# A change to a kernel

A Trainium2 kernel in Tile. Each change is traced through the code before it is run; then its result is given, and at the end why.

## The inputs

From the reference program:

~~~python
kernel_name = 'mk_prb_d2_jaxref_r8_b16a71'
~~~

The reference program's inputs, by name, type and shape:

~~~text
L0_attn_x: float32 [16, 256, 256]
L0_attn_w_qkv: float32 [768, 256]
L0_attn_w_swiglu: float32 [2048, 256]
L0_attn_w_out: float32 [256, 1024]
L0_ffn_gate_w: float32 [256, 32]
L0_ffn_e_bias: float32 [32]
L0_ffn_Wu: float32 [32, 256, 128]
L0_ffn_Wd: float32 [32, 128, 256]
L0_ffn_Wsu: float32 [256, 512]
L0_ffn_Wsd: float32 [512, 256]
L1_attn_Wq_w: float32 [256, 256]
L1_attn_Wq_b: float32 [256]
L1_attn_Wo_w: float32 [256, 256]
L1_attn_Wo_b: float32 [256]
L1_attn_rms_w: float32 [256]
L1_ffn_gate_w: float32 [8, 256]
L1_ffn_gate_b: float32 [8]
L1_ffn_w1: bfloat16 [8, 176, 256]
L1_ffn_w2: bfloat16 [8, 256, 176]
L1_ffn_w3: bfloat16 [8, 176, 256]
L1_ffn_sw1: bfloat16 [176, 256]
L1_ffn_sw2: bfloat16 [256, 176]
L1_ffn_sw3: bfloat16 [176, 256]
~~~

## The kernel

This version passes the check below. Parts that the changes do not touch are left out, as marked.

~~~python
from contextlib import ExitStack
import concourse.bass as bass
import concourse.tile as tile
from concourse import mybir
# ... lines 5 to 10 stand in the diff
AX = mybir.AxisListType
PSUM = bass.MemoryType.PSUM
P = 128
D = 256
KC = D // P
B, S = 16, 256
T = B * S
GT = 512
NG = T // GT
TT = GT // P
F0 = 1024
NF0 = F0 // P
E0, I0 = 32, 128
NGR, TOPG, TOPK0 = 4, 2, 4
SI = 512
NSI = SI // P
H, DK = 16, 16
# ... lines 28 to 39 stand in the diff
    r = np.arange(P)
    c[:, C_ID : C_ID + P] = np.eye(P)
    c[:, C_TRI : C_TRI + P] = r[:, None] <= r[None, :]
    c[:, C_ONE : C_ONE + P] = 1.0
    c[:, C_MASK + P : C_MASK + 2 * P] = np.where(r[None, :] <= r[:, None], 0.0, NEG)
    f = np.float32
    inv = f(1.0) / np.power(f(10000.0), np.arange(0, DK, 2, dtype=f) / f(DK))
    ang = np.arange(S, dtype=f)[:, None] * inv[None, :]
    cos, sin = np.cos(ang).astype(f), np.sin(ang).astype(f)
    both = np.concatenate([cos, cos], 1).reshape(2, P, DK)
    turn = np.concatenate([-sin, sin], 1).reshape(2, P, DK)
    c[:, C_COS : C_COS + 32] = both.transpose(1, 0, 2).reshape(P, 32)
    c[:, C_SIN : C_SIN + 32] = turn.transpose(1, 0, 2).reshape(P, 32)
    c[:, C_EO] = 0.25 * ((r // DK) % 2 == 0)
    c[:, C_EO + 1] = 0.25 * ((r // DK) % 2 == 1)
# ... lines 55 to 60 stand in the diff
@with_exitstack
# ... lines 62 to 68 stand in the diff
    nc = tc.nc
    xg = x.rearrange("(g t p) d -> g p t d", p=P, t=TT)
    og = out.rearrange("(g t p) d -> g p t d", p=P, t=TT)
    def kc_rows(ap):
        return ap.rearrange("(k p) n -> p k n", p=P)
    const = ctx.enter_context(tc.tile_pool(name="const", bufs=1))
    xpool = ctx.enter_context(tc.tile_pool(name="xres", bufs=1))
    wres = ctx.enter_context(tc.tile_pool(name="wres", bufs=1))
    cst = const.tile([P, C_END], F32, name="cst")
    nc.sync.dma_start(cst, consts)
    xs = [xpool.tile([P, TT, D], F32, tag=f"x{g}", name=f"x{g}") for g in range(NG)]
    nc.sync.dma_start(xs[0], xg[0])
    ident = cst[:, C_ID : C_ID + P]
    tri = cst[:, C_TRI : C_TRI + P]
    ones = cst[:, C_ONE : C_ONE + P]
    mask = cst[:, C_MASK : C_MASK + 2 * P]
    wqkvsu_t = wres.tile([P, KC, 3 * D + SI], F32, tag="wA", name="wqkvsu")
    nc.sync.dma_start(wqkvsu_t[:, :, : 3 * D], kc_rows(w_qkv))
    g0_t = const.tile([P, KC, E0], F32, name="g0")
    nc.sync.dma_start(g0_t, kc_rows(gate0))
    eb_t = const.tile([P, E0], F32, name="eb")
    nc.sync.dma_start(eb_t, e_bias.partition_broadcast(P))
    wsw_t = wres.tile([P, KC, 2 * F0], F32, tag="wB", name="wsw")
    nc.sync.dma_start(wsw_t, kc_rows(w_sw))
    nc.sync.dma_start(wqkvsu_t[:, :, 3 * D :], kc_rows(wsu))
# ... lines 94 to 99 stand in the diff
        yi = y.bitcast(I32)
        nc.vector.tensor_scalar(yi, v.bitcast(I32), 1, None, ALU.arith_shift_right)
        nc.vector.tensor_scalar(yi, yi, -1.0, float(0x5F3759DF), ALU.mult, ALU.add)
        for _ in range(4):
            nc.vector.tensor_tensor(t, y, y, ALU.mult)
# ... lines 105 to 111 stand in the diff
            nc.vector.bn_stats(st[:, t, :], xt[:, t, :])
            nc.vector.bn_aggr(mv[:, t, :], st[:, t, :])
        var = work.tile([P, TT], F32, tag="var", name="var")
        nc.vector.tensor_scalar(var, mv[:, :, 1], LN_EPS, None, ALU.add)
        rstd = rsqrt(work, var, TT, "ln")
# ... lines 117 to 123 stand in the diff
            junk = work.tile([P, D], F32, tag="junk", name="junk")
            nc.scalar.activation(junk, xn, AF.Square, accum_out=ssq[:, t : t + 1])
            nc.gpsimd.tensor_tensor(xt[:, t, :], xt[:, t, :], xn, ALU.add)
            xns.append(xn)
        for k in range(KC):
            tp = ps.tile([P, TT, P], F32, tag="a", name="tp")
            for t in range(TT):
                nc.tensor.transpose(tp[:, t, :], xns[t][:, k * P : (k + 1) * P], ident)
            flat = tp.rearrange("p t n -> p (t n)")
            if k % 2:
                nc.scalar.copy(xnT[:, k, :], flat)
            else:
                nc.vector.tensor_copy(xnT[:, k, :], flat)
        ms = work.tile([P, TT], F32, tag="ms", name="ms")
        nc.vector.tensor_scalar(ms, ssq, 1.0 / D, RMS_EPS, ALU.mult, ALU.add)
        return rsqrt(work, ms, TT, "rms")
# ... lines 140 to 165 stand in the diff
            sb = work.tile([P, GT], F32, tag="h", name="osb", bufs=4)
            if bias is not None:
                nc.scalar.activation(sb, oT[k], AF.Identity, bias=bias[:, k : k + 1])
            elif k % 2:
                nc.scalar.copy(sb, oT[k])
            else:
                nc.vector.tensor_copy(sb, oT[k])
            sbs.append(sb)
        for j in range(TT // 2):
            tp = ps.tile([P, 2, D], F32, tag="a", name="tpo")
            for t in range(2):
                for k in range(KC):
                    c = (2 * j + t) * P
                    nc.tensor.transpose(
                        tp[:, t, k * P : (k + 1) * P], sbs[k][:, c : c + P], ident
                    )
# ... lines 182 to 201 stand in the diff
                    lg[:, t, :], lambda k: xnT[:, k, t * P : (t + 1) * P], lambda k: g0_t[:, k, :]
                )
            sc = work.tile([P, TT, E0], F32, tag="sc", name="sc")
            nc.scalar.activation(sc, lg, AF.Exp, scale=-1.0)
            nc.vector.tensor_scalar(sc, sc, 1.0, None, ALU.add)
            nc.vector.reciprocal(sc, sc)
            sfc = work.tile([P, TT, E0], F32, tag="sfc", name="sfc", bufs=1)
            nc.vector.tensor_tensor(
                sfc, sc, eb_t.unsqueeze(1).to_broadcast([P, TT, E0]), ALU.add
            )
            g8 = work.tile([P, TT * NGR, 8], F32, tag="g8", name="g8", bufs=1)
            grp = sfc.rearrange("p t (g e) -> p (t g) e", g=NGR)
            for i in range(TT * NGR):
                nc.vector.max(g8[:, i, :], grp[:, i, :])
            gs = work.tile([P, TT, NGR], F32, tag="gs", name="gs", bufs=1)
            nc.vector.tensor_tensor(
                gs.rearrange("p t g -> p (t g)"), g8[:, :, 0], g8[:, :, 1], ALU.add
            )
            four = [P, TT, NGR, NGR]
            rival = gs.unsqueeze(2).to_broadcast(four)
            own = gs.unsqueeze(3).to_broadcast(four)
            ge = work.tile(four, F32, tag="ge", name="ge", bufs=1)
            gt = work.tile(four, F32, tag="gt", name="gt", bufs=1)
            nc.vector.tensor_tensor(ge, rival, own, ALU.is_ge)
            nc.vector.tensor_tensor(gt, rival, own, ALU.is_gt)
            lt = cst[:, C_LT : C_LT + 16].unsqueeze(1).to_broadcast([P, TT, 16])
            gef, gtf = (a.rearrange("p t i j -> p t (i j)") for a in (ge, gt))
            nc.vector.tensor_tensor(gef, gef, lt, ALU.mult)
            nc.vector.tensor_tensor(gtf, gtf, gef, ALU.max)
            rank = work.tile([P, TT * NGR], F32, tag="rank", name="rank", bufs=1)
            nc.vector.tensor_reduce(
                rank, gt.rearrange("p t i j -> p (t i) j"), AX.X, ALU.add
            )
            nc.vector.tensor_scalar(rank, rank, TOPG - 0.5, None, ALU.is_lt)
            nc.vector.tensor_tensor(
# ... lines 237 to 257 stand in the diff
                for j in range(2):
                    t = 2 * b + j
                    r = rs[:, t : t + 1]
                    lhs = lambda k, t=t: xnT[:, k, t * P : (t + 1) * P]
                    qk = ps.tile([P, 2, D], F32, tag="a", name="qk")
                    matmul_k(
                        qk.rearrange("p a d -> p (a d)"), lhs, lambda k: wqkvsu_t[:, k, : 2 * D]
                    )
                    v = ps.tile([P, D], F32, tag="d", name="v", bufs=2)
                    matmul_k(v, lhs, lambda k: wqkvsu_t[:, k, 2 * D : 3 * D])
                    ssq = work.tile([P, 2], F32, tag="ssq2", name="ssq2")
                    for a in range(2):
                        junk = work.tile([P, D], F32, tag="junk", name="junk2")
                        nc.scalar.activation(
                            junk, qk[:, a, :], AF.Square, scale=r, accum_out=ssq[:, a : a + 1]
                        )
                    ms = work.tile([P, 2], F32, tag="ms2", name="ms2")
                    nc.vector.tensor_scalar(ms, ssq, 1.0 / D, RMS_EPS, ALU.mult, ALU.add)
                    rr = rsqrt(work, ms, 2, "qk")
                    nq = work.tile([P, 1], F32, tag="nq", name="nq")
                    nk = work.tile([P, 1], F32, tag="nk", name="nk")
                    nc.vector.scalar_tensor_tensor(nq, rr[:, 0:1], -1.0, r, ALU.mult, ALU.mult)
                    nc.vector.tensor_tensor(nk, rr[:, 1:2], r, ALU.mult)
# ... lines 281 to 287 stand in the diff
                    )
                    wcs.append(wc.rearrange("p a d -> p (a d)"))
                    e1s.append(e1)
                ys = []
                for j in range(2):
                    cum = ps.tile([P, 2, D], F32, tag="a", name="cum")
                    cumf = cum.rearrange("p a d -> p (a d)")
                    for i in range(j + 1):
                        nc.tensor.matmul(
                            cumf,
                            lhsT=tri if i == j else ones,
                            rhs=wcs[i],
                            start=(i == 0),
                            stop=(i == j),
                        )
                    den = work.tile([P, D], F32, tag="den", name="den", bufs=1)
                    nc.vector.scalar_tensor_tensor(
                        den, cum[:, 1, :], 1e-6, e1s[j], ALU.add, ALU.mult
                    )
                    nc.vector.reciprocal(den, den)
                    y = work.tile([P, D], F32, tag="y", name="y")
                    nc.vector.tensor_tensor(y, cum[:, 0, :], den, ALU.mult)
                    ys.append(y)
                tp = ps.tile([P, KC, S], F32, tag="a", name="tpy")
                for j in range(2):
                    for k in range(KC):
                        nc.tensor.transpose(
# ... lines 315 to 322 stand in the diff
                for k in range(KC):
                    nc.tensor.matmul(
                        oT[k],
                        lhsT=wdn_t[:, c, k * P : (k + 1) * P],
                        rhs=h,
                        start=(c == 0),
                        stop=(c == NF0 + NSI - 1),
                    )
            for f in range(NF0):
                u = ps.tile([P, GT], F32, tag="a", name="u")
                gg = ps.tile([P, GT], F32, tag="a", name="gg")
                matmul_k(
                    gg,
                    lambda k: wsw_t[:, k, F0 + f * P : F0 + (f + 1) * P],
                    lambda k: yT[:, k, :],
                )
                matmul_k(u, lambda k: wsw_t[:, k, f * P : (f + 1) * P], lambda k: yT[:, k, :])
                sg = work.tile([P, GT], F32, tag="s", name="sg", bufs=2)
                nc.scalar.activation(sg, gg, AF.Silu)
                h = work.tile([P, GT], F32, tag="h", name="h", bufs=4)
                nc.vector.tensor_tensor(h, sg, u, ALU.mult)
                down(f, h)
            for f in range(NSI):
                u = ps.tile([P, GT], F32, tag="a", name="su")
                c = 3 * D + f * P
                matmul_k(u, lambda k: wqkvsu_t[:, k, c : c + P], lambda k: xnT[:, k, :])
                down(NF0 + f, relu2(u))
            add_back(work, ps, oT, xs[g], xs[g])
        def relu2(u):
            r = work.tile([P, GT], F32, tag="s", name="r", bufs=2)
            nc.scalar.activation(r, u, AF.Relu)
# ... lines 354 to 388 stand in the diff
    nc.gpsimd.dma_start(w3_t, kc_rows(w3))
    w2_t = wres.tile([P, NF1, D], F32, tag="wA", name="w2")
    full = (NF1 - 1) * P
    nc.gpsimd.dma_start(w2_t[:, : NF1 - 1, :], kc_rows(w2[:full, :]))
    nc.gpsimd.dma_start(w2_t[: F1 - full, NF1 - 1, :], w2[full:, :])
    wq_t = const.tile([P, KC, D], F32, name="wq")
    nc.sync.dma_start(wq_t, kc_rows(wq))
    wo_t = const.tile([P, KC, D], F32, name="wo")
    nc.sync.dma_start(wo_t, kc_rows(wo))
    bq_t = const.tile([P, D], F32, name="bq")
    nc.sync.dma_start(bq_t, bq.partition_broadcast(P))
    bo_t = const.tile([P, KC], F32, name="bo")
    nc.sync.dma_start(bo_t, bo)
    rw_t = const.tile([P, KC], F32, name="rw")
    nc.sync.dma_start(rw_t, rms_w)
    g1_t = const.tile([P, KC, E1], F32, name="g1")
    nc.sync.dma_start(g1_t, kc_rows(gate1))
    gb_t = const.tile([P, E1], F32, name="gb")
    nc.sync.dma_start(gb_t, gate_b.partition_broadcast(P))
    es_t = const.tile([E1 + 1, NF1 * P], F32, name="es")
    nc.sync.dma_start(es_t, esel)
    for k in range(KC):
        nc.vector.tensor_scalar(
            wq_t[:, k, :], wq_t[:, k, :], rw_t[:, k : k + 1], None, ALU.mult
        )
    with ExitStack() as l1:
        work = l1.enter_context(tc.tile_pool(name="work1", bufs=2))
        ps = l1.enter_context(tc.tile_pool(name="ps1", bufs=3, space=PSUM))
        def route1(xnT):
            lg = ps.tile([P, TT, E1], F32, tag="a", name="lg1")
            for t in range(TT):
                matmul_k(
                    lg[:, t, :], lambda k: xnT[:, k, t * P : (t + 1) * P], lambda k: g1_t[:, k, :]
                )
            n = [P, TT, E1]
            def small(tag):
                return work.tile(n, F32, tag=tag, name=tag)
            e, u, d, l, q = (small(f"sp{i}") for i in range(5))
            nc.scalar.activation(e, lg, AF.Abs)
            nc.scalar.activation(e, e, AF.Exp, scale=-1.0)
            nc.vector.tensor_scalar(u, e, 1.0, None, ALU.add)
            nc.vector.tensor_scalar(d, u, -1.0, None, ALU.add)
            nc.vector.tensor_scalar(q, d, 0.0, None, ALU.is_equal)
            nc.scalar.activation(l, u, AF.Ln)
            nc.vector.tensor_tensor(l, l, q, ALU.add)
            nc.vector.tensor_tensor(d, d, q, ALU.add)
            nc.vector.reciprocal(d, d)
            nc.vector.tensor_tensor(l, l, d, ALU.mult)
            nc.vector.tensor_tensor(l, l, e, ALU.mult)
            sp = small("sp")
            nc.vector.scalar_tensor_tensor(sp, lg, 0.0, l, ALU.max, ALU.add)
            pos = small("pos")
            nc.vector.tensor_scalar(pos, sp, 1e-37, None, ALU.max)
            y = rsqrt(work, pos.rearrange("p t e -> p (t e)"), TT * E1, "sq")
# ... lines 443 to 449 stand in the diff
            tp = ps.tile([E1 + 1, GT], F32, tag="a", name="tpc")
            for t in range(TT):
                nc.tensor.matmul(
                    tp[:, t * P : (t + 1) * P], lhsT=cw[:, t, :], rhs=ident, start=True, stop=True
                )
            cwT = work.tile([E1 + 1, GT], F32, tag="cwT", name="cwT")
            nc.vector.tensor_copy(cwT, tp)
            return cwT
        def attend(b, xnT, rs, oT):
            qv = work.tile([P, 2, D], F32, tag="qv", name="qv")
            qr = work.tile([P, 2, D], F32, tag="qr", name="qr")
            tmp = work.tile([P, 2, D], F32, tag="tmp", name="tmp")
            pq = ps.tile([P, 2, D], F32, tag="a", name="pq")
            for j in range(2):
                t = 2 * b + j
                matmul_k(
                    pq[:, j, :], lambda k: xnT[:, k, t * P : (t + 1) * P], lambda k: wq_t[:, k, :]
                )
                nc.vector.scalar_tensor_tensor(
                    qv[:, j, :], pq[:, j, :], rs[:, t : t + 1], bq_t, ALU.mult, ALU.add
                )
                v3, r3, t3 = (a[:, j, :].rearrange("p (h d) -> p h d", d=DK) for a in (qv, qr, tmp))
                hd = DK // 2
                cos = cst[:, C_COS + j * DK : C_COS + (j + 1) * DK].unsqueeze(1)
                sin = cst[:, C_SIN + j * DK : C_SIN + (j + 1) * DK].unsqueeze(1)
                nc.gpsimd.tensor_tensor(r3, v3, cos.to_broadcast([P, H, DK]), ALU.mult)
                half = [P, H, hd]
                nc.gpsimd.tensor_tensor(
                    t3[:, :, :hd], v3[:, :, hd:], sin[:, :, :hd].to_broadcast(half), ALU.mult
                )
                nc.gpsimd.tensor_tensor(
                    t3[:, :, hd:], v3[:, :, :hd], sin[:, :, hd:].to_broadcast(half), ALU.mult
                )
                nc.gpsimd.tensor_tensor(r3, r3, t3, ALU.add)
            tp = ps.tile([P, KC, S], F32, tag="a", name="tpq")
            for j in range(2):
                for c in range(KC):
                    nc.tensor.transpose(
                        tp[:, c, j * P : (j + 1) * P], qr[:, j, c * P : (c + 1) * P], ident
                    )
            kT = work.tile([P, KC, S], F32, tag="kT", name="kT")
            nc.scalar.copy(kT, tp)
            qT = []
            for par in range(2):
                a = work.tile([P, KC, S], F32, tag=f"qT{par}", name=f"qT{par}")
                nc.vector.tensor_scalar(
                    a, tp, cst[:, C_EO + par : C_EO + par + 1], None, ALU.mult
                )
                qT.append(a)
            sums = work.tile([P, 2, H], F32, tag="sums", name="sums")
            po = ps.tile([P, 2, D], F32, tag="d", name="po", bufs=1)
            def scores(i, r, heads, dst):
                n = (i + 1) * P
                nh = len(heads)
                sp = ps.tile([P, nh, n], F32, tag="a", name="sp")
                rows = slice(32 * r, 32 * r + 32)
                for s, (c, par) in enumerate(heads):
                    nc.tensor.matmul(
                        sp[:, s, :],
                        lhsT=qT[par][rows, c, i * P : (i + 1) * P],
                        rhs=kT[rows, c, :n],
# ... lines 511 to 513 left out
                m = mask[:, 2 * P - n :].unsqueeze(1).to_broadcast([P, nh, n])
                nc.vector.tensor_tensor(dst, sp, m, ALU.add)
                nm = work.tile([P, 4], F32, tag="nm", name="nm", bufs=4)
                nc.vector.tensor_reduce(nm[:, :nh], dst, AX.X, ALU.max, negate=True)
# ... lines 518 to 526 left out
            def flip(src, which):
                tp = ps.tile([P, 4, P], F32, tag="a", name="tpp")
                for s in range(4):
                    nc.tensor.transpose(tp[:, s, :], src[:, s, :], ident)
                sb = work.tile([P, 4, P], F32, tag="pT", name="pT", bufs=4)
                if which:
                    nc.scalar.copy(sb, tp)
                else:
                    nc.vector.tensor_copy(sb, tp)
                return sb
            for r in range(4):
                heads = [(c, par) for c in range(KC) for par in range(2)]
                s0 = work.tile([P, 4, P], F32, tag="sc", name="s0", bufs=4)
# ... lines 540 to 550 left out
                for c in range(KC):
                    s1 = work.tile([P, 2, S], F32, tag="sc", name="s1", bufs=4)
# ... lines 553 to 566 left out
            nc.vector.tensor_tensor(
                o.rearrange("p a (h d) -> p (a h) d", d=DK),
                po.rearrange("p a (h d) -> p (a h) d", d=DK),
                sums.rearrange("p a h -> p (a h)").unsqueeze(2).to_broadcast([P, 2 * H, DK]),
                ALU.mult,
            )
            tp = ps.tile([P, KC, S], F32, tag="a", name="tpo2")
            for j in range(2):
                for c in range(KC):
                    nc.tensor.transpose(
                        tp[:, c, j * P : (j + 1) * P], o[:, j, c * P : (c + 1) * P], ident
                    )
            nc.scalar.copy(oT[:, :, b * S : (b + 1) * S], tp)
        def mix1(g):
            xnT = work.tile([P, KC, GT], F32, tag="xnT", name="xnT1")
            rs = norms(work, ps, xs[g], xnT)
            cwT = route1(xnT)
            aT = work.tile([P, KC, GT], F32, tag="aT", name="aT")
            for b in range(GT // S):
                attend(b, xnT, rs, aT)
            return xnT, cwT, aT
        def experts1(g, xnT, cwT, aT):
            oT = [ps.tile([P, GT], F32, tag=f"o{k}", name=f"p{k}", bufs=1) for k in range(KC)]
            for c in range(NF1):
                n = min(P, F1 - c * P)
                h1 = ps.tile([P, GT], F32, tag="f", name="h1", bufs=2)
                h3 = ps.tile([P, GT], F32, tag="f", name="h3", bufs=2)
                matmul_k(
                    h1[:n], lambda k: w1_t[:, k, c * P : c * P + n], lambda k: xnT[:, k, :]
                )
                matmul_k(
                    h3[:n], lambda k: w3_t[:, k, c * P : c * P + n], lambda k: xnT[:, k, :]
                )
                cb = ps.tile([P, GT], F32, tag="f", name="cb", bufs=2)
# ... lines 601 to 603 left out
                s = work.tile([P, GT], F32, tag="s", name="s1", bufs=3)
                nc.scalar.activation(s[:n], h1[:n], AF.Silu)
                h = work.tile([P, GT], F32, tag="h", name="h1s", bufs=4)
                nc.vector.tensor_tensor(h[:n], s[:n], h3[:n], ALU.mult)
                nc.vector.tensor_tensor(h[:n], h[:n], cb[:n], ALU.mult)
# ... lines 609 to 611 left out
                        lhsT=w2_t[:n, c, k * P : (k + 1) * P],
                        rhs=h[:n],
                        start=(c == 0),
                        stop=False,
                    )
            for k in range(KC):
                for c in range(KC):
                    nc.tensor.matmul(
                        oT[k],
                        lhsT=wo_t[:, c, k * P : (k + 1) * P],
                        rhs=aT[:, c, :],
                        start=False,
                        stop=(c == KC - 1),
                    )
            res = work.tile([P, TT, D], F32, tag="res", name="res")
            add_back(work, ps, oT, xs[g], res, bias=bo_t)
            nc.sync.dma_start(og[g], res)
        nxt = mix1(0)
        for g in range(NG):
            cur = nxt
            if g + 1 < NG:
                nxt = mix1(g + 1)
            experts1(g, *cur)
def kernel(**inputs):
    import concourse.bacc as bacc
    import numpy as np
    from concourse.bass_utils import run_bass_kernel_spmd
    a = {k: np.asarray(v) for k, v in inputs.items()}
    c, sel = constants()
    w2 = np.concatenate(
        [a["L1_ffn_w2"].transpose(0, 2, 1).reshape(E1 * I1, D), a["L1_ffn_sw2"].T], 0
    )
    def up(w, sw):
        return np.concatenate([a[w].reshape(E1 * I1, D), a[sw]], 0).T
    arrays = {
        "x": a["L0_attn_x"].reshape(T, D),
        "w_qkv": a["L0_attn_w_qkv"].T,
        "w_sw": a["L0_attn_w_swiglu"].T,
# ... lines 650 to 657 stand in the diff
        "bq": a["L1_attn_Wq_b"],
        "wo": a["L1_attn_Wo_w"].T,
        "bo": a["L1_attn_Wo_b"].reshape(KC, P).T,
        "rms_w": a["L1_attn_rms_w"].reshape(KC, P).T,
        "gate1": a["L1_ffn_gate_w"].T,
        "gate_b": a["L1_ffn_gate_b"],
        "w1": up("L1_ffn_w1", "L1_ffn_sw1"),
        "w2": w2,
        "w3": up("L1_ffn_w3", "L1_ffn_sw3"),
        "consts": c,
        "esel": sel,
    }
    nc = bacc.Bacc("TRN2", target_bir_lowering=False, num_devices=1)
    sent, args = {}, []
    for name, v in arrays.items():
        v = np.ascontiguousarray(v)
        sent[f"in_{name}"] = v
        args.append(
            nc.dram_tensor(f"in_{name}", v.shape, mybir.dt.from_np(v.dtype), kind="ExternalInput").ap()
        )
    args.append(nc.dram_tensor("out", (T, D), F32, kind="ExternalOutput").ap())
    with tile.TileContext(nc) as tc:
        two_layers(tc, *args)
    r = run_bass_kernel_spmd(nc, [sent], core_ids=[0])
    return r.results[0]["out"].reshape(B, S, D)
~~~

## The check

Each version is built for the chip and then run in the instruction-level simulator with its race detector on. The run must end, and the outputs must be finite and agree with the reference within bounds. A version can fail by a data race, a semaphore race, a deadlock, NaN or inf, wrong values, a read of memory that it has not written, or a refusal by the build. The simulator fills memory that was never written with NaN and refuses most reads of bytes that still belong to an earlier tile. Tile gives a tile its slot at its first write; tiles of one tag take their slots in the order in which the code first writes them, while other ready work may be reordered; a deadlock over slots is found when the kernel is built.

## Change 1, to the kernel above

~~~diff
--- before.py
+++ after.py
@@ -5,6 +5,7 @@
 from concourse._compat import with_exitstack
 F32 = mybir.dt.float32
 I32 = mybir.dt.int32
+BF16 = mybir.dt.bfloat16
 U32 = mybir.dt.uint32
 AF = mybir.ActivationFunctionType
 ALU = mybir.AluOpType
@@ -28,12 +29,16 @@
 E1, I1, TOPK1 = 8, 176, 2
 F1 = (E1 + 1) * I1
 NF1 = -(-F1 // P)
+ET = 256
+ES = ET // P
+MT = (T * TOPK0 + E0 * (ET - 1)) // ET
 LN_EPS = 1e-5
 RMS_EPS = 1.1920929e-07
 NEG = -1e30
 C_ID, C_TRI, C_ONE, C_MASK = 0, 128, 256, 384
 C_COS, C_SIN, C_EO, C_LT, C_IOTA = 640, 672, 704, 706, 722
-C_END = 754
+C_ROW = 754
+C_END = 755
 def constants():
     import numpy as np
     c = np.zeros((P, C_END), np.float32)
@@ -55,6 +60,7 @@
     i = np.arange(NGR)
     c[:, C_LT : C_LT + 16] = (i[None, :] < i[:, None]).reshape(1, 16)
     c[:, C_IOTA : C_IOTA + 32] = np.arange(32)
+    c[:, C_ROW] = r
     sel = np.zeros((E1 + 1, NF1 * P), np.float32)
     sel[np.arange(F1) // I1, np.arange(F1)] = 1.0
     return c, sel
@@ -62,7 +68,7 @@
 def two_layers(
     ctx: ExitStack,
     tc: tile.TileContext,
-    x, w_qkv, w_sw, w_out, gate0, e_bias, wu, wd, wsu, wsd,
+    x, w_qkv, w_sw, w_out, gate0, e_bias, wud, wsu, wsd,
     wq, bq, wo, bo, rms_w, gate1, gate_b, w1, w2, w3,
     consts, esel, out,
 ):
@@ -94,6 +100,10 @@
     wdn_t = wres.tile([P, NF0 + NSI, D], F32, tag="wC", name="wdn")
     nc.sync.dma_start(wdn_t[:, :NF0, :], kc_rows(w_out))
     nc.sync.dma_start(wdn_t[:, NF0:, :], kc_rows(wsd))
+    tri_b = const.tile([P, P], BF16, name="tri_b")
+    nc.vector.tensor_copy(tri_b, tri)
+    ones_b = const.tile([P, P], BF16, name="ones_b")
+    nc.vector.tensor_copy(ones_b, ones)
     def rsqrt(pool, v, n, tag):
         y = pool.tile([P, n], F32, tag=f"{tag}y", name=f"{tag}y")
         t = pool.tile([P, n], F32, tag=f"{tag}t", name=f"{tag}t")
@@ -105,7 +115,7 @@
             nc.vector.scalar_tensor_tensor(t, t, -0.5, v, ALU.mult, ALU.mult)
             nc.vector.scalar_tensor_tensor(y, t, 1.5, y, ALU.add, ALU.mult)
         return y
-    def norms(work, ps, xt, xnT):
+    def norms(work, ps, xt, xnT, keep=None):
         st = work.tile([P, TT, 6], F32, tag="st", name="st")
         mv = work.tile([P, TT, 2], F32, tag="mv", name="mv")
         for t in range(TT):
@@ -117,7 +127,7 @@
         ssq = work.tile([P, TT], F32, tag="ssq", name="ssq")
         xns = []
         for t in range(TT):
-            xn = work.tile([P, D], F32, tag="xn", name="xn")
+            xn = keep[:, t, :] if keep is not None else work.tile([P, D], F32, tag="xn", name="xn")
             nc.vector.tensor_scalar(
                 xn, xt[:, t, :], mv[:, t, 0:1], rstd[:, t : t + 1], ALU.subtract, ALU.mult
             )
@@ -140,26 +150,30 @@
     def matmul_k(ps_ap, lhs, rhs):
         for k in range(KC):
             nc.tensor.matmul(ps_ap, lhsT=lhs(k), rhs=rhs(k), start=(k == 0), stop=(k == KC - 1))
-    def chosen(work, key, n, k, tag):
+    def one_hot(work, fi, n, k, tag):
+        oh = work.tile([P, TT * k, n], F32, tag=f"{tag}oh", name=f"{tag}oh", bufs=1)
+        nc.vector.tensor_tensor(
+            oh,
+            cst[:, C_IOTA : C_IOTA + n].unsqueeze(1).to_broadcast([P, TT * k, n]),
+            fi.unsqueeze(2).to_broadcast([P, TT * k, n]),
+            ALU.is_equal,
+        )
+        return oh
+    def chosen(work, key, n, k, tag, fi=None):
         m8 = work.tile([P, TT, 8], F32, tag=f"{tag}m8", name=f"{tag}m8")
         i8 = work.tile([P, TT, 8], U32, tag=f"{tag}i8", name=f"{tag}i8")
         for t in range(TT):
             nc.vector.max(m8[:, t, :], key[:, t, :])
             nc.vector.max_index(i8[:, t, :], m8[:, t, :], key[:, t, :])
-        fi = work.tile([P, TT, k], F32, tag=f"{tag}fi", name=f"{tag}fi")
-        nc.vector.tensor_copy(fi, i8[:, :, :k])
-        oh = work.tile([P, TT * k, n], F32, tag=f"{tag}oh", name=f"{tag}oh")
-        nc.vector.tensor_tensor(
-            oh,
-            cst[:, C_IOTA : C_IOTA + n].unsqueeze(1).to_broadcast([P, TT * k, n]),
-            fi.rearrange("p t k -> p (t k)").unsqueeze(2).to_broadcast([P, TT * k, n]),
-            ALU.is_equal,
-        )
+        if fi is None:
+            fi = work.tile([P, TT * k], F32, tag=f"{tag}fi", name=f"{tag}fi")
+        nc.vector.tensor_copy(fi.rearrange("p (t k) -> p t k", k=k), i8[:, :, :k])
+        oh = one_hot(work, fi, n, k, tag)
         sel = work.tile([P, TT, n], F32, tag=f"{tag}sel", name=f"{tag}sel")
         nc.vector.tensor_reduce(
             sel, oh.rearrange("p (t k) n -> p t n k", k=k), AX.X, ALU.add
         )
-        return sel
+        return sel, oh
     def add_back(work, ps, oT, xt, dst, bias=None):
         sbs = []
         for k in range(KC):
@@ -182,20 +196,34 @@
             s = slice(2 * j, 2 * j + 2)
             nc.vector.tensor_tensor(dst[:, s, :], xt[:, s, :], tp, ALU.add)
     with ExitStack() as l0:
-        wmoe = l0.enter_context(tc.tile_pool(name="wmoe", bufs=1))
+        keep = l0.enter_context(tc.tile_pool(name="keep", bufs=1))
         work = l0.enter_context(tc.tile_pool(name="work0", bufs=2))
         ps = l0.enter_context(tc.tile_pool(name="ps0", bufs=4, space=PSUM))
-        wu_t = wmoe.tile([P, KC, E0 * I0], F32, name="wu")
-        wd_t = wmoe.tile([P, E0, D], F32, name="wd")
-        wur, wdr = kc_rows(wu), wd.rearrange("p (e d) -> p e d", d=D)
-        for q in range(4):
-            c = slice(q * E0 * I0 // 4, (q + 1) * E0 * I0 // 4)
-            nc.sync.dma_start(wu_t[:, :, c], wur[:, :, c])
-            e = slice(q * E0 // 4, (q + 1) * E0 // 4)
-            nc.sync.dma_start(wd_t[:, e, :], wdr[:, e, :])
+        dram = l0.enter_context(tc.tile_pool(name="dram", bufs=1, space=bass.MemoryType.DRAM))
         for g in range(1, NG):
             nc.sync.dma_start(xs[g], xg[g])
-        def route0(xnT):
+        xns = [keep.tile([P, TT, D], F32, tag=f"xn{g}", name=f"xn{g}") for g in range(NG)]
+        xnTs = {}
+        firsts = keep.tile([P, NG * TT * TOPK0], F32, name="firsts")
+        ranks = keep.tile([P, NG * TT, E0], F32, name="ranks")
+        wks = keep.tile([P, NG * TT * TOPK0], F32, name="wks")
+        slots = keep.tile([P, NG * TT * TOPK0], U32, name="slots")
+        count = keep.tile([P, E0], BF16, name="count")
+        nc.vector.memset(count, 0.0)
+        eid = keep.tile([1, P], I32, name="eid")
+        x_sorted = dram.tile([MT * ET, D], F32, name="x_sorted")
+        y_sorted = dram.tile([MT * ET, D], F32, name="y_sorted")
+        xsr = x_sorted.rearrange("(m s p) d -> m p s d", p=P, s=ES)
+        ysr = y_sorted.rearrange("(m s p) d -> m p s d", p=P, s=ES)
+        zero = keep.tile([P, D], F32, name="zero")
+        nc.gpsimd.memset(zero, 0.0)
+        FILL = 10 * ES
+        zeros = x_sorted.rearrange("(r p) d -> p r d", p=P)
+        for m in range(0, MT * ES, FILL):
+            n = min(FILL, MT * ES - m)
+            nc.sync.dma_start(zeros[:, m : m + n, :], zero.unsqueeze(1).to_broadcast([P, n, D]))
+        wudr = wud.rearrange("(e p) n -> e p n", p=P)
+        def route0(g, xnT):
             lg = ps.tile([P, TT, E0], F32, tag="a", name="lg")
             for t in range(TT):
                 matmul_k(
@@ -237,21 +265,106 @@
                 grp, grp, rank.unsqueeze(2).to_broadcast([P, TT * NGR, 8]), ALU.mult
             )
             nc.vector.tensor_scalar(sfc, sfc, 0.0, None, ALU.add)
-            sel = chosen(work, sfc, E0, TOPK0, "r0")
-            nc.vector.tensor_tensor(sel, sel, sc, ALU.mult)
+            n = TT * TOPK0
+            sel, oh = chosen(work, sfc, E0, TOPK0, "r0", firsts[:, g * n : (g + 1) * n])
+            oh4 = oh.rearrange("p (t k) n -> p t k n", k=TOPK0)
+            nc.vector.tensor_tensor(
+                oh4,
+                oh4,
+                sc.unsqueeze(2).to_broadcast([P, TT, TOPK0, E0]),
+                ALU.mult,
+            )
+            wk = wks[:, g * n : (g + 1) * n]
+            nc.vector.tensor_reduce(wk, oh, AX.X, ALU.add)
+            wk3 = wk.rearrange("p (t k) -> p t k", k=TOPK0)
             ws = work.tile([P, TT], F32, tag="ws", name="ws")
-            nc.vector.tensor_reduce(ws, sel, AX.X, ALU.add)
+            nc.vector.tensor_reduce(ws, wk3, AX.X, ALU.add)
             nc.vector.tensor_scalar(ws, ws, 1e-20, None, ALU.add)
             nc.vector.reciprocal(ws, ws)
-            comb = work.tile([P, TT, E0], F32, tag="comb", name="comb")
+            nc.vector.tensor_scalar(ws, ws, 2.5, None, ALU.mult)
+            nc.vector.tensor_tensor(
+                wk3, wk3, ws.unsqueeze(2).to_broadcast([P, TT, TOPK0]), ALU.mult
+            )
+            selb = work.tile([P, TT, E0], BF16, tag="selb", name="selb")
+            nc.vector.tensor_copy(selb, sel)
+            rk = ps.tile([P, TT, E0], F32, tag="a", name="rk")
             for t in range(TT):
-                nc.vector.tensor_scalar(
-                    comb[:, t, :], sel[:, t, :], ws[:, t : t + 1], 2.5, ALU.mult, ALU.mult
-                )
-            return comb
-        def mix0(g):
-            xnT = work.tile([P, KC, GT], F32, tag="xnT", name="xnT")
-            rs = norms(work, ps, xs[g], xnT)
+                nc.tensor.matmul(rk[:, t, :], lhsT=tri_b, rhs=selb[:, t, :], start=True, stop=False)
+                nc.tensor.matmul(rk[:, t, :], lhsT=ones_b, rhs=count, start=False, stop=True)
+                nc.vector.tensor_tensor(count, count, selb[:, t, :], ALU.add)
+            nc.scalar.copy(ranks[:, g * TT : (g + 1) * TT, :], rk)
+        def place():
+            tot = ps.tile([P, E0], F32, tag="a", name="tot")
+            nc.tensor.matmul(tot, lhsT=ones_b, rhs=count, start=True, stop=True)
+            ni = work.tile([P, E0], I32, tag="ni", name="ni")
+            nc.vector.tensor_scalar(ni, tot, float(ET - 1), None, ALU.add)
+            nc.vector.tensor_scalar(ni, ni, ET.bit_length() - 1, None, ALU.arith_shift_right)
+            tiles = work.tile([P, E0], F32, tag="tiles", name="tiles", bufs=1)
+            nc.vector.tensor_copy(tiles, ni)
+            end = tiles
+            step = 1
+            while step < E0:
+                nxt = work.tile([P, E0], F32, tag="end", name="end")
+                nc.vector.tensor_copy(nxt[:, :step], end[:, :step])
+                nc.vector.tensor_tensor(
+                    nxt[:, step:], end[:, step:], end[:, : E0 - step], ALU.add
+                )
+                end = nxt
+                step *= 2
+            base = work.tile([P, E0], F32, tag="base", name="base", bufs=1)
+            nc.vector.tensor_tensor(base, end, tiles, ALU.subtract)
+            nc.vector.tensor_scalar(base, base, float(ET), -1.0, ALU.mult, ALU.add)
+            past = work.tile([P, E0], F32, tag="past", name="past", bufs=1)
+            nc.vector.tensor_scalar(
+                past, end, cst[:, C_ROW : C_ROW + 1], None, ALU.is_le
+            )
+            ecol = work.tile([P, 1], F32, tag="ecol", name="ecol", bufs=1)
+            nc.vector.tensor_reduce(ecol, past, AX.X, ALU.add)
+            nc.vector.tensor_scalar(ecol, ecol, float(E0 - 1), None, ALU.min)
+            erow = ps.tile([1, P], F32, tag="a", name="erow")
+            nc.tensor.matmul(erow, lhsT=ecol, rhs=ident, start=True, stop=True)
+            nc.vector.tensor_copy(eid, erow)
+            n = TT * TOPK0
+            for g in range(NG):
+                oh = one_hot(work, firsts[:, g * n : (g + 1) * n], E0, TOPK0, "r0")
+                at = work.tile([P, TT, E0], F32, tag="at", name="at")
+                nc.vector.tensor_tensor(
+                    at,
+                    ranks[:, g * TT : (g + 1) * TT, :],
+                    base.unsqueeze(1).to_broadcast([P, TT, E0]),
+                    ALU.add,
+                )
+                oh4 = oh.rearrange("p (t k) n -> p t k n", k=TOPK0)
+                nc.vector.tensor_tensor(
+                    oh4,
+                    oh4,
+                    at.unsqueeze(2).to_broadcast([P, TT, TOPK0, E0]),
+                    ALU.mult,
+                )
+                row = work.tile([P, TT * TOPK0], F32, tag="row", name="row")
+                nc.vector.tensor_reduce(row, oh, AX.X, ALU.add)
+                nc.vector.tensor_copy(slots[:, g * n : (g + 1) * n], row)
+                for t in range(TT):
+                    for k in range(TOPK0):
+                        c = g * n + t * TOPK0 + k
+                        ins = nc.gpsimd.indirect_dma_start(
+                            out=x_sorted,
+                            out_offset=bass.IndirectOffsetOnAxis(ap=slots[:, c : c + 1], axis=0),
+                            in_=xns[g][:, t, :],
+                            in_offset=None,
+                        ).ins
+                        if scattered:
+                            tc.declare_no_dep(ins, group="rows", reason="rows are distinct")
+                        tc.add_to_no_dep_group("rows", ins)
+                        scattered.append(ins)
+        scattered, loads = [], []
+        def prep0(g):
+            xnTs[g] = keep.tile([P, KC, GT], F32, tag="xnT", name="xnT", bufs=5)
+            rs = norms(work, ps, xs[g], xnTs[g], keep=xns[g])
+            route0(g, xnTs[g])
+            return rs
+        def mix0(g, rs):
+            xnT = xnTs[g]
             yT = work.tile([P, KC, GT], F32, tag="yT", name="yT", bufs=1)
             for b in range(GT // S):
                 wcs, e1s = [], []
@@ -281,7 +394,7 @@
                     e1 = work.tile([P, D], F32, tag="e1", name="e1")
                     nc.scalar.activation(e1, qk[:, 0, :], AF.Exp, scale=nq)
                     nc.gpsimd.tensor_scalar(e1, e1, 1.0, None, ALU.add)
-                    wc = work.tile([P, 2, D], F32, tag="wc", name="wc", bufs=3)
+                    wc = work.tile([P, 2, D], F32, tag="wc", name="wc", bufs=2)
                     nc.scalar.activation(wc[:, 1, :], qk[:, 1, :], AF.Exp, scale=nk)
                     nc.vector.scalar_tensor_tensor(
                         wc[:, 0, :], v, r, wc[:, 1, :], ALU.mult, ALU.mult
@@ -315,8 +428,7 @@
                             tp[:, k, j * P : (j + 1) * P], ys[j][:, k * P : (k + 1) * P], ident
                         )
                 nc.scalar.copy(yT[:, :, b * S : (b + 1) * S], tp)
-            comb = route0(xnT)
-            return xnT, yT, comb
+            return yT
         def dense0(g, xnT, yT):
             oT = [ps.tile([P, GT], F32, tag=f"o{k}", name=f"o{k}", bufs=1) for k in range(KC)]
             def down(c, h):
@@ -354,35 +466,80 @@
             a = work.tile([P, GT], F32, tag="h", name="a", bufs=4)
             nc.scalar.activation(a, r, AF.Square)
             return a
-        def experts0(g, xnT, comb):
-            for e in range(E0):
-                u = ps.tile([P, GT], F32, tag="a", name="eu")
-                matmul_k(
-                    u, lambda k: wu_t[:, k, e * I0 : (e + 1) * I0], lambda k: xnT[:, k, :]
-                )
-                a = relu2(u)
-                for j in range(TT // 2):
-                    o = ps.tile([P, 2, D], F32, tag="d", name="ed", bufs=2)
-                    for i in range(2):
-                        t = 2 * j + i
-                        nc.tensor.matmul(
-                            o[:, i, :],
-                            lhsT=a[:, t * P : (t + 1) * P],
-                            rhs=wd_t[:, e, :],
-                            start=True,
-                            stop=True,
-                        )
-                        xt = xs[g][:, t, :]
-                        nc.vector.scalar_tensor_tensor(
-                            xt, o[:, i, :], comb[:, t, e : e + 1], xt, ALU.mult, ALU.add
-                        )
-        nxt = mix0(0)
+        def expert_tile(m):
+            xr = work.tile([P, ES, D], F32, tag="xr", name="xr", bufs=2)
+            load = nc.sync.dma_start(xr, xsr[m]).ins
+            for ins in scattered if m == 0 else []:
+                tc.add_manual_dep(
+                    load,
+                    ins.name,
+                    mybir.DependencyInfo(mybir.DependencyClass.Sync, mybir.DependencyReason.DATA),
+                    reason="the rows have landed",
+                )
+            w = work.tile([P, 2 * I0 + D], F32, tag="w", name="w", bufs=2)
+            with tc.issue_after(loads[-1] if loads else load):
+                v = nc.sync.value_load(eid[0:1, m : m + 1], min_val=0, max_val=E0 - 1)
+            loads.append(nc.sync.dma_start(w, wudr[v]).ins)
+            tp = ps.tile([P, KC, ET], F32, tag="a", name="tpx")
+            for k in range(KC):
+                for i in range(ES):
+                    nc.tensor.transpose(
+                        tp[:, k, i * P : (i + 1) * P], xr[:, i, k * P : (k + 1) * P], ident
+                    )
+            xT = work.tile([P, KC, ET], F32, tag="xT", name="xT")
+            nc.vector.tensor_copy(xT, tp)
+            u = ps.tile([P, ET], F32, tag="d", name="eu", bufs=2)
+            matmul_k(u, lambda k: w[:, k * I0 : (k + 1) * I0], lambda k: xT[:, k, :])
+            r = work.tile([P, ET], F32, tag="er", name="er")
+            nc.scalar.activation(r, u, AF.Relu)
+            a = work.tile([P, ET], F32, tag="ea", name="ea")
+            nc.gpsimd.tensor_tensor(a, r, r, ALU.mult)
+            o = ps.tile([P, ES, D], F32, tag="a", name="ed")
+            for i in range(ES):
+                nc.tensor.matmul(
+                    o[:, i, :],
+                    lhsT=a[:, i * P : (i + 1) * P],
+                    rhs=w[:, 2 * I0 :],
+                    start=True,
+                    stop=True,
+                )
+            y = work.tile([P, ES, D], F32, tag="ey", name="ey")
+            nc.scalar.copy(y, o)
+            nc.sync.dma_start(ysr[m], y)
+        def combine(g):
+            n = TT * TOPK0
+            for t in range(TT):
+                for k in range(TOPK0):
+                    c = g * n + t * TOPK0 + k
+                    y = work.tile([P, D], F32, tag="yk", name="yk", bufs=3)
+                    nc.gpsimd.indirect_dma_start(
+                        out=y,
+                        out_offset=None,
+                        in_=y_sorted,
+                        in_offset=bass.IndirectOffsetOnAxis(ap=slots[:, c : c + 1], axis=0),
+                    )
+                    xt = xs[g][:, t, :]
+                    nc.vector.scalar_tensor_tensor(
+                        xt, y, wks[:, c : c + 1], xt, ALU.mult, ALU.add
+                    )
+        done, rss = 0, []
         for g in range(NG):
-            xnT, yT, comb = nxt
-            dense0(g, xnT, yT)
+            while len(rss) < min(NG, 2 * g + 3):
+                rss.append(prep0(len(rss)))
+            if g == 0:
+                yT = mix0(0, rss[0])
+            if len(rss) == NG and not scattered:
+                place()
+            dense0(g, xnTs[g], yT)
             if g + 1 < NG:
-                nxt = mix0(g + 1)
-            experts0(g, xnT, comb)
+                yT = mix0(g + 1, rss[g + 1])
+            if g >= NG // 2:
+                upto = MT * (g - NG // 2 + 1) // (NG - NG // 2)
+                while done < upto:
+                    expert_tile(done)
+                    done += 1
+        for g in range(NG):
+            combine(g)
     w1_t = wres.tile([P, KC, F1], F32, tag="wB", name="w1")
     nc.gpsimd.dma_start(w1_t, kc_rows(w1))
     w3_t = wres.tile([P, KC, F1], F32, tag="wC", name="w3")
@@ -443,7 +600,7 @@
             nc.vector.tensor_tensor(sp, sp, y.rearrange("p (t e) -> p t e", e=E1), ALU.mult)
             key = small("key")
             nc.vector.tensor_tensor(key, sp, gb_t.unsqueeze(1).to_broadcast(n), ALU.add)
-            sel = chosen(work, key, E1, TOPK1, "r1")
+            sel, _ = chosen(work, key, E1, TOPK1, "r1")
             cw = work.tile([P, TT, E1 + 1], F32, tag="cw", name="cw")
             nc.vector.memset(cw, 1.0)
             nc.vector.tensor_tensor(cw[:, :, :E1], sel, sp, ALU.mult)
@@ -650,8 +807,13 @@
         "w_out": a["L0_attn_w_out"].T,
         "gate0": a["L0_ffn_gate_w"],
         "e_bias": a["L0_ffn_e_bias"],
-        "wu": a["L0_ffn_Wu"].transpose(1, 0, 2).reshape(D, E0 * I0),
-        "wd": a["L0_ffn_Wd"].transpose(1, 0, 2).reshape(I0, E0 * D),
+        "wud": np.concatenate(
+            [
+                a["L0_ffn_Wu"].reshape(E0, KC, P, I0).transpose(0, 2, 1, 3).reshape(E0, P, KC * I0),
+                a["L0_ffn_Wd"],
+            ],
+            2,
+        ).reshape(E0 * P, KC * I0 + D),
         "wsu": a["L0_ffn_Wsu"],
         "wsd": a["L0_ffn_Wsd"],
         "wq": a["L1_attn_Wq_w"].T,
~~~

### Trace

1. Hunks in order.
- `BF16`; `ET = 256`, `ES = 2`, `MT = (16384 + 32*255)//256 = 95`; `C_ROW = 754`, `C_END = 755`; `c[:, C_ROW] = r`.
- `wud` replaces `wu`, `wd`; const tiles `tri_b`, `ones_b` in bf16.
- `norms` writes `xn` into `keep`; `one_hot` is split out, `oh` has `bufs=1`; `chosen` returns `sel, oh`.
- Pool `wmoe` goes; pools `keep` and `dram` come, with `xns`, `firsts`, `ranks`, `wks`, `slots`, `count`, `eid`, `zero`, `x_sorted`, `y_sorted` and zero-fill DMAs.
- `route0` writes `wks` and `count`, and `ranks` through PSUM `rk`; `place` forms slots and scatters; `prep0` takes tag `xnT` with `bufs=5`.
- `wc` goes from 3 to 2 buffers; `mix0` returns `yT`.
- `expert_tile`, `combine` and a new main loop; `route1` unpacks a pair; the host packs `wud`.

2. Main loop and tag `xnT`, five slots. g=0: prep 0,1,2, mix0(0), dense0(0), mix0(1); three slots, tile 0 ends. g=1: prep 3,4; tiles 1 to 4 live; dense0(1) ends tile 1. g=2: prep 5,6; tiles 2 to 6, five live. dense0(2) ends tile 2. g=3: prep 7; tiles 3 to 7, five live; then `place()`. Does a sixth ever wait on later code? Tile 5 needs tile 0's readers, tile 6 tile 1's, tile 7 tile 2's, all written earlier. Five is enough.

3. `wc` with `bufs=2`: each `b` writes two tiles, both read by the `cum` matmuls of the same `b`. The next pair waits on those matmuls only. `oh` with `bufs=1`: in layer 0 its last reader is the `tensor_reduce` into `wk` or `row`, before the next `one_hot`. Tag `end`: each step reads one tile and writes the next, two live. PSUM in `ps0`: tag a 4 banks, d 2, o0 and o1 2, total 8; `tpx` and `ed` are 512 fp32, one bank each. No cycle appears.

4. SBUF bytes per partition during layer 0.
- const: `cst` 3020, `g0` 256, `eb` 128, `tri_b`/`ones_b` 512, plus `wq`, `wo`, `bq`, `es` and the small ones about 11900 if counted from the start: about 15.5 KiB.
- `xres` 32 KiB. `wres`: wA max(10240, 13·1024=13312), wB 16384, wC max(12288, 2·1584·4=12672): 41.4 KiB.
- `keep`: `xns` 32 KiB, `xnT` 20 KiB, `ranks` 4 KiB, `zero` 1 KiB, four of 0.5 KiB, `count`: about 59.1 KiB.
- `work0` in KiB: junk 2, h 8, s 4, yT 4, e1 2, wc 4, den 1, y 2, xr 4, w 4, xT 4, er 2, ea 2, ey 4, yk 3, oh 2, sc 1, sfc 0.5, g8 0.5, ge/gt 0.5, sel 1, selb 0.5, at 1, small tags about 3: about 60.
The sum is about 208 KiB by this rough count, against the roughly 208 KiB that the Trainium skill, SBUF — State Buffer, gives as usable. In bytes: const 3040+256+128+512+2048+2048+1024+32+32+64+32+6656 = 15872; xres 32768; wres 42368; keep 32768+20480+4096+1024+2048+64 = 60480; work0 large tags 52·1024 = 53248 (through oh), mid tags 5120. Subtotal 209856. Small tags at 32-byte padding, two buffers: norms about 850, m8/i8 512, gs, rank, ws 200, qk scalars 400, place 900: about 2900. Total about 212750 against about 208 KiB. The margin is smaller than the error of this count; padding and the exact limit are not printed. The point stays open as a possible refusal. The passing version held 15360+32768+42368+65536 plus its work pool, so it was of the same order.

5. Ranks. `rk[:, t, :]`: `tri_b` with `start=True` gives the inclusive count within the tile; `ones_b` times `count` adds earlier tiles. The four `t` share one bank; each group ends before the next start, and a start clears bits, not data (the Trainium skill, PSUM — Partial Sum Buffer). `count` per partition reaches at most 32, exact in bf16. Is a bf16 accumulation refused? `tensor_tensor(count, count, selb, add)` is an elementwise add, not a reduce; the Trainium skill does not say that it is barred, so a small risk stays.

6. `place`. `ni = tot + 255` is an exact integer; `256.bit_length() - 1 = 8`; the shift gives ceil(tot/256). The doubling prefix with steps 1,2,4,8,16 gives inclusive `end`. `base = (end - tiles)*256 - 1`; with inclusive rank ≥ 1 the first slot is start·256. Largest slot < 95·256 = 24320 rows, exact in fp32, cast to U32. Four distinct experts per token and distinct ranks make rows unique. `past` on partition m counts experts with `end <= m`, which is tile m's expert, capped at 31; empty experts are skipped. `erow` transposes through `ident`; `eid` holds 128 entries, m ≤ 94.

7. Scatter ordering. Each scatter reads a `slots` column and `xns[g][:, t, :]`, and writes `x_sorted` after the zero fills (190 row blocks, nine of 20 and one of 10). `declare_no_dep(ins, group="rows")` drops edges only among scatters. Could the first scatter stand for the zero-fill order of later ones? The first scatter is not exempt, later ones drop only group edges; whether Tile still links them to the fills depends on its access history, not printed. Do loads of `xsr[m]` wait for every scatter? For m=0, `add_manual_dep(load, ins.name, Sync)` covers all 128, if the argument order makes `load` the waiter; the reason string says so. For m ≥ 1 there is no manual edge. Those loads issue from `nc.sync` and the weight chain uses `issue_after`, but `xr` load 1 has a free slot (`bufs=2`) and could be placed before load 0. It then relies on the tracked read-after-write on `x_sorted`. If only the last scatter is remembered, the order of this load after the earlier ones is left open here, unless load 0's wait on the same sequencer precedes. Both loads become ready no earlier than that last scatter, which Pool issues last, so load 0 is likely first by priority. A race is possible, not shown.

8. Experts. `upto` runs 23, 47, 71, 95 for g = 4 to 7, after `place` at g=3. `wudr[v]` is [128, 512]: columns k·128 hold Wu rows k·128+p, matching `xT[:, k, :]`; columns 256 on hold Wd row p. `u` is [I0, 256], `a = relu²` on gpsimd reads SBUF only. Padding rows are zeros and stay finite. All 95 tiles of `y_sorted` are written, so the gathers in `combine` read written rows.

9. Values. `xns` holds the `xn` whose transpose fed the old experts; `norms` adds into `xt`, leaving `xn` intact. `wk` = score of each pick, scaled by 2.5/sum, as `comb` was. `combine` adds after all `dense0`. Four `xn` views no longer rotate through a tag. `expert_tile` is defined before the loop runs, and `scattered` before `place` is called.

10. Weighing. No fault certain on every schedule was found; indices, slots and arithmetic agree. Open risks, in the order met: an SBUF total at the limit (step 4), the bf16 add, then the scatter-to-load order. The riskiest access is the `xsr[m]` load, closed by the `add_manual_dep` on load 0 and the sync queue behind it. The version is expected to pass, with refusal for space the likeliest alternative.

Verdict before the run: it passes the check (chance of passing: 57 in 100).

### Result

The version passed the check.

## Why change 1 passed

A near version produced NaN or inf:

~~~text
NonfiniteError: x_sorted_124 has 16384 nan elements, 25%
~~~

From that version to this one:

~~~diff
--- before.py
+++ after.py
@@ -216,4 +216,11 @@
         xsr = x_sorted.rearrange("(m s p) d -> m p s d", p=P, s=ES)
         ysr = y_sorted.rearrange("(m s p) d -> m p s d", p=P, s=ES)
+        zero = keep.tile([P, D], F32, name="zero")
+        nc.gpsimd.memset(zero, 0.0)
+        FILL = 10 * ES
+        zeros = x_sorted.rearrange("(r p) d -> p r d", p=P)
+        for m in range(0, MT * ES, FILL):
+            n = min(FILL, MT * ES - m)
+            nc.sync.dma_start(zeros[:, m : m + n, :], zero.unsqueeze(1).to_broadcast([P, n, D]))
         wudr = wud.rearrange("(e p) n -> e p n", p=P)
         def route0(g, xnT):
@@ -505,5 +512,5 @@
                 for k in range(TOPK0):
                     c = g * n + t * TOPK0 + k
-                    y = work.tile([P, D], F32, tag="yk", name="yk", bufs=4)
+                    y = work.tile([P, D], F32, tag="yk", name="yk", bufs=3)
                     nc.gpsimd.indirect_dma_start(
                         out=y,
~~~

The exposed place is the load `nc.sync.dma_start(xr, xsr[m])`, which reads all 256 rows of a tile of `x_sorted`. The tensor has 95·256 = 24320 rows, and the 128 scatters write only 128·128 = 16384 of them. The other 7936 rows are padding: `base` starts each expert on a multiple of `ET`, and tiles past the last expert are loaded too. The lines that keep it right are `nc.gpsimd.memset(zero, 0.0)` and the fill loop into `zeros[:, m : m + n, :]`, which covers all 190 row blocks (nine DMAs of 20, one of 10).

The near version lacks them. Its only other difference, `bufs=4` for tag `yk`, is one more slot in `combine` and writes nothing to `x_sorted`. The deciding rule comes from the check and the message: never-written memory holds NaN, and a NaN on the way stops the run. The message counts 16384 NaN elements as 25%, so the access spans about 65536 elements. That fits one [128, 2, 256] tile with 64 unwritten rows. The message names no instruction; it is likely the `xsr[m]` load of an expert's partly filled tile. The kernel before the change had no `x_sorted`.

By the code, padding rows stay in their own rows through both matmuls, and `combine` gathers only rows named in `slots`, so finite stale padding would likely not reach `out` on a chip (not run).

The trace in hindsight. Step 8 decided it: "Padding rows are zeros and stay finite", resting on the fill count in step 7. Step 10 ranked the scatter-to-load order above this.

Two small counts in step 4 are false: "place 900" is 1056 bytes, and "norms about 850" is 704. With `gs`, `rank`, `ws` at 192 and the qk scalars at 384, the total becomes 212704, still under about 212,800.

The result settles, for build and simulator, the space margin, the bf16 `count` add and the ordering doubts of step 7, which rested on guesses about Tile's access history and load priority. Step 7 is also false in saying that load 1 "could be placed before load 0": both loads are first writes of tag `xr`, and by the check's rule tiles of one tag are first written in code order. Steps 2 and 3 skipped the `rs` tiles kept in `rss` on two slots; the build found no cycle there.

To carry over. When a change scatters rows into a padded DRAM buffer and reloads it in whole tiles, count the rows loaded against the rows scattered, and find the fill that writes the difference before the first load.
